# Graph message passing with segment sum, linear layer, residual and layernorm

A Trainium2 kernel in raw Bass, and a series of changes to it. Each change is traced through the code, then its result is given.

The kernel cuts 400,000 edges into 125 batches of 3,200. For each batch the Pool queue gathers source rows, the vector engine adds edge features and builds one-hot marks, the scalar engine applies ReLU, and the tensor engine sums 25 matmuls into a 192-column PSUM window, which the vector engine adds into `aggT`, the first 32 rows of `hT`. Batches rotate through four `index`, `rows` and `msg` slots and two `onehot` and `win` slots, and a branch with 66 windows per batch handles batches whose `dst` values lie 192 or more apart. Beforehand, 25 groups of PE transposes pass `x` through two `xT` PSUM buffers into `hT`, where the scaled copy seeds `aggT`. At the end, ten output groups are multiplied by mean-free weights and normalised; all ordering between engines is by explicit semaphores.

## The reference

~~~python
import numpy as np
import jax
import jax.numpy as jnp
def _softmax(x, axis=-1):
    return jax.nn.softmax(x, axis=axis)
def _gelu(x):
    return jax.nn.gelu(x, approximate=True)
def _silu(x):
    return jax.nn.silu(x)
def _sigmoid(x):
    return jax.nn.sigmoid(x)
def _layernorm(x, axis=-1, eps=1e-05):
    m = jnp.mean(x, axis=axis, keepdims=True)
    v = jnp.var(x, axis=axis, keepdims=True)
    return (x - m) / jnp.sqrt(v + eps)
def _scatter_add(tgt, idx, src, axis=0):
    return tgt.at[idx].add(src)
def _segment_sum(src, seg, n):
    return jax.ops.segment_sum(src, seg, n)
kernel_name = 'mk_gnn_resnorm_d1_gnn_r8_849a8b'
def setup_inputs(seed: int=0):
    np.random.seed(seed)
    _w = jnp.asarray
    def _rec_inputs():
        import jax
        import jax.numpy as jnp
        _gk = jax.random.key(seed)
        x = -0.0005121 + 1.001 * jax.random.normal(jax.random.fold_in(_gk, 1), (12500, 32), jnp.float32)
        src = jax.random.randint(jax.random.fold_in(_gk, 2), (400000,), 0, 12500, jnp.int32)
        dst = jax.random.randint(jax.random.fold_in(_gk, 3), (400000,), 0, 12500, jnp.int32)
        _o = jnp.argsort(dst, stable=True)
        src = src[_o]
        dst = dst[_o]
        edge_attr_32 = -9.77346e-05 + 0.999888 * jax.random.normal(jax.random.fold_in(_gk, 12), (400000, 32), jnp.float32)
        return (x, src, dst, edge_attr_32)
    x, src, dst, edge_attr_32 = _rec_inputs()
    def _L0_gnn_setup():
        import jax, jax.numpy as jnp
        import numpy as np
        N_NODES = 12500
        N_EDGES = 200000
        D = 32
        key = jax.random.key(seed)
        k1, k2, k3, k4, k5 = jax.random.split(key, 5)
        node_inputs = jax.random.normal(k1, (N_NODES, D), dtype=jnp.float32)
        edge_inputs = jax.random.normal(k2, (N_EDGES, D), dtype=jnp.float32)
        src = jax.random.randint(k3, (N_EDGES,), 0, N_NODES, dtype=jnp.int32)
        dst = jax.random.randint(k4, (N_EDGES,), 0, N_NODES, dtype=jnp.int32)
        lim = 1.0 / np.sqrt(D)
        W = jax.random.uniform(k5, (D, D), minval=-lim, maxval=lim, dtype=jnp.float32)
        b = jnp.zeros((D,), dtype=jnp.float32)
        eps = jnp.zeros((1,), dtype=jnp.float32)
        return {'node_inputs': node_inputs, 'edge_inputs': edge_inputs, 'src': src, 'dst': dst, 'W': W, 'b': b, 'eps': eps}
    _L0_gnn_all = _L0_gnn_setup()
    _L0_gnn_in = {k: v for k, v in _L0_gnn_all.items() if k in ('W', 'b', 'eps')}
    del _L0_gnn_all
    return {'x': x, 'src': src, 'dst': dst, 'edge_attr_32': edge_attr_32, 'L0_gnn_W': _L0_gnn_in['W'], 'L0_gnn_b': _L0_gnn_in['b'], 'L0_gnn_eps': _L0_gnn_in['eps']}
def reference(x, src, dst, edge_attr_32, L0_gnn_W, L0_gnn_b, L0_gnn_eps):
    import jax
    import jax.numpy as jnp
    def _L0_gnn_ref(node_inputs, edge_inputs, src, dst, W, b, eps):
        import jax, jax.numpy as jnp
        import numpy as np
        N_NODES = 12500
        N_EDGES = 200000
        D = 32
        msg = jax.nn.relu(node_inputs[src] + edge_inputs)
        agg = jax.ops.segment_sum(msg, dst, num_segments=N_NODES)
        h = (1.0 + eps[0]) * node_inputs + agg
        return h @ W.T + b
    x = _layernorm(x + _L0_gnn_ref(x, edge_attr_32, src, dst, L0_gnn_W, L0_gnn_b, L0_gnn_eps), axis=-1)
    return x
_drawn_inputs = setup_inputs
def setup_inputs(seed=0):
    import zlib
    import numpy as np
    out = dict(_drawn_inputs(seed))
    spreads = {'L0_gnn_b': (0.0, 0.708)}
    factors = {}
    for name, (base, spread) in spreads.items():
        noise = np.random.default_rng([zlib.crc32(name.encode()), seed]).standard_normal(out[name].shape)
        drawn = base * np.exp(spread * noise) if base else spread * noise
        out[name] = jnp.asarray(drawn.astype(out[name].dtype))
    for name, factor in factors.items():
        out[name] = (out[name] * factor).astype(out[name].dtype)
    return out
~~~

## The kernel

This version passes the check below.

~~~python
import concourse.bass as bass
from concourse import mybir
from contextlib import ExitStack
P = 128
def gnn_kernel(nc, x, src, dst, edge, weight, bias, eps, out):
    F32, I32 = mybir.dt.float32, mybir.dt.int32
    ALU, ACT, AX = mybir.AluOpType, mybir.ActivationFunctionType, mybir.AxisListType
    NODES, D = x.shape
    EDGES = src.shape[0]
    TILES = 25
    BATCH = P * TILES
    BATCHES = EDGES // BATCH
    RING = 4
    PEEL = RING + (BATCHES - RING) % RING
    ROUNDS = (BATCHES - PEEL) // RING
    WINDOW = 192
    WINDOWS = -(-NODES // WINDOW)
    ROW = TILES * D
    NP = 125
    NT = NODES // NP
    TGROUP = 4
    OGROUP = 10
    OGROUPS = NT // OGROUP
    LN_EPS = 1e-5
    assert EDGES == BATCH * BATCHES and NODES == NP * NT and PEEL + ROUNDS * RING == BATCHES
    assert NT % TGROUP == 0 and NT % OGROUP == 0 and BATCHES <= P
    src_v = src.rearrange("(b p j) -> b p j", p=P, j=TILES)
    dst_v = dst.rearrange("(b p j) -> p b j", p=P, j=TILES)
    dst_rows = dst.rearrange("(b e) -> b e", e=BATCH)
    edge_v = edge.rearrange("(b p j) f -> b p (j f)", p=P, j=TILES)
    x_v = x.rearrange("(p t) f -> p t f", t=NT)
    out_v = out.rearrange("(p t) f -> p t f", t=NT)
    base_dram = nc.dram_tensor("base_dram", [1, BATCHES], F32, kind="Internal").ap()
    ctx = ExitStack()
    with ctx:
        def sb(name, shape, dt=F32):
            return ctx.enter_context(nc.sbuf_tensor(name, shape, dt))
        def ps(name, shape):
            return ctx.enter_context(nc.psum_tensor(name, shape, F32))
        def sem(name):
            return ctx.enter_context(nc.semaphore(name))
        index = [sb(f"index{s}", [P, TILES], I32) for s in range(RING)]
        rows = [sb(f"rows{s}", [P, ROW]) for s in range(RING)]
        msg = [sb(f"msg{s}", [P, ROW]) for s in range(RING)]
        onehot = [sb(f"onehot{s}", [P, TILES, WINDOW]) for s in range(2)]
        win = [ps(f"win{s}", [P, 512]) for s in range(2)]
        PAD = (WINDOWS + 1) * WINDOW
        hT = sb("hT", [2 * D + 1, PAD])
        aggT = hT[0:D, :]
        x_sb = sb("x_sb", [NP, NT, D])
        rel = sb("rel", [P, BATCHES, TILES])
        base_all = sb("base_all", [P, BATCHES])
        base_row = sb("base_row", [1, BATCHES], I32)
        span_row = sb("span_row", [1, BATCHES])
        span_max = sb("span_max", [1, 1], I32)
        dst_sb = sb("dst_sb", [P, BATCHES, TILES], I32)
        dst_b = sb("dst_b", [BATCHES, BATCH], I32)
        dmin = sb("dmin", [BATCHES, 1])
        dmax = sb("dmax", [BATCHES, 1])
        base_i = sb("base_i", [BATCHES, 1], I32)
        span = sb("span", [BATCHES, 1])
        iota_sb = sb("iota_sb", [P, WINDOW], I32)
        lane_i = sb("lane_i", [P, 1], I32)
        lane = sb("lane", [P, 1])
        ident = sb("ident", [P, P])
        eps_sb = sb("eps_sb", [D, 1])
        scale = sb("scale", [D, 1])
        w_sb = sb("w_sb", [D, D])
        wb = sb("wb", [2 * D + 1, D])
        wmean = sb("wmean", [2 * D + 1, 1])
        far = sb("far", [P, TILES])
        lneps = sb("lneps", [NP, 1])
        passes_done = sb("passes_done", [1, 1])
        iota = ps("iota", [P, 512])
        xT = [ps(f"xT{s}", [P, 512]) for s in range(2)]
        z = [ps(f"z{s}", [P, 512]) for s in range(2)]
        var = sb("var", [NP, NT])
        rstd = sb("rstd", [NP, NT])
        y_sb = x_sb
        sq = [sb(f"sq{s}", [NP, OGROUP, D]) for s in range(2)]
        index_loaded = [sem(f"index_loaded{s}") for s in range(RING)]
        edges_loaded = [sem(f"edges_loaded{s}") for s in range(RING)]
        rows_gathered = [sem(f"rows_gathered{s}") for s in range(RING)]
        sums_ready = sem("sums_ready")
        msgs_ready = sem("msgs_ready")
        onehot_ready = sem("onehot_ready")
        win_ready = sem("win_ready")
        win_added = sem("win_added")
        dst_loaded = sem("dst_loaded")
        x_loaded = sem("x_loaded")
        small_loaded = sem("small_loaded")
        bases_ready = sem("bases_ready")
        base_written = sem("base_written")
        base_rows_loaded = sem("base_rows_loaded")
        base_all_loaded = sem("base_all_loaded")
        gathers_started = sem("gathers_started")
        iota_ready = sem("iota_ready")
        ident_ready = sem("ident_ready")
        setup_step = sem("setup_step")
        wT_ready = sem("wT_ready")
        wb_ready = sem("wb_ready")
        bias_loaded = sem("bias_loaded")
        xT_ready = sem("xT_ready")
        scale_ready = sem("scale_ready")
        rel_ready = sem("rel_ready")
        span_ready = sem("span_ready")
        h_started = sem("h_started")
        x_copied = sem("x_copied")
        agg_ready = sem("agg_ready")
        z_ready = sem("z_ready")
        ln_step = sem("ln_step")
        sq_ready = sem("sq_ready")
        var_ready = sem("var_ready")
        std_ready = sem("std_ready")
        out_ready = sem("out_ready")
        out_stored = sem("out_stored")
        far_loaded = sem("far_loaded")
        far_gathered = sem("far_gathered")
        far_sums = sem("far_sums")
        far_msgs = sem("far_msgs")
        far_step = sem("far_step")
        far_onehot = sem("far_onehot")
        far_win = sem("far_win")
        far_added = sem("far_added")
        block = ctx.enter_context(nc.Block())
        def batches(eng, step):
            for b in range(PEEL):
                step(b, b % RING, b // RING)
            with eng.Fori(0, ROUNDS) as i:
                for u in range(RING):
                    step(i * RING + (PEEL + u), (PEEL + u) % RING, i + (PEEL + u) // RING)
        h_v = hT[:, 0:NODES].rearrange("f (p t) -> f t p", t=NT)
        def xT_group(g):
            return xT[g % 2][0:D, 0:TGROUP * NP].rearrange("f (t p) -> f t p", p=NP)
        def z_group(g):
            return z[g % 2][0:NP, 0:OGROUP * D].rearrange("p (t f) -> p t f", f=D)
        def one(ap3, b):
            return ap3[bass.ds(b, 1), :, :].rearrange("o p f -> (o p) f")
        @block.sync
        def _(sp):
            sp.dma_start(index[0][:, :], src_v[0]).then_inc(index_loaded[0], 16)
            sp.dma_start(dst_b[:, :], dst_rows).then_inc(dst_loaded, 16)
            sp.dma_start(x_sb[:, :, :], x_v).then_inc(x_loaded, 16)
            sp.dma_start(w_sb[:, :], weight).then_inc(small_loaded, 16)
            sp.dma_start(eps_sb[:, :], eps.rearrange("(a b) -> a b", a=1).to_broadcast([D, 1])).then_inc(small_loaded, 16)
            sp.dma_start(wb[2 * D:2 * D + 1, :], bias.rearrange("(a f) -> a f", a=1)).then_inc(bias_loaded, 16)
            def load(b, slot, use):
                first = isinstance(use, int) and use == 0
                if not first:
                    sp.wait_ge(rows_gathered[slot], use * (16 * TILES))
                if not (first and slot == 0):
                    sp.dma_start(index[slot][:, :], one(src_v, b)).then_inc(index_loaded[slot], 16)
                if not first:
                    sp.wait_ge(win_ready, b - RING + 1)
                sp.dma_start(msg[slot][:, :], one(edge_v, b)).then_inc(edges_loaded[slot], 16)
            batches(sp, load)
            sp.wait_ge(span_ready, 1)
            reach = sp.value_load(span_max[0:1, 0:1], min_val=0, max_val=NODES)
            with sp.If(reach >= WINDOW):
                with sp.Fori(0, BATCHES) as b:
                    sp.wait_ge(far_added, b * WINDOWS + 1)
                    sp.dma_start(index[0][:, :], one(src_v, b)).then_inc(far_loaded, 16)
                    sp.dma_start(msg[0][:, :], one(edge_v, b)).then_inc(far_loaded, 16)
            for g in range(OGROUPS):
                t = slice(g * OGROUP, (g + 1) * OGROUP)
                sp.wait_ge(out_ready, g + 1)
                sp.dma_start(out_v[:, t, :], y_sb[:, t, :]).then_inc(out_stored, 16)
            sp.wait_ge(out_stored, 16 * OGROUPS)
        @block.gpsimd
        def _(pool):
            nc.gpsimd.iota(iota_sb[:, :], pattern=[[1, WINDOW]], base=0, channel_multiplier=0).then_inc(iota_ready, 1)
            nc.gpsimd.iota(lane_i[:, :], pattern=[[0, 1]], base=0, channel_multiplier=1).then_inc(iota_ready, 1)
            def gather_tiles(slot, done):
                pool.sem_inc(gathers_started, 1)
                for j in range(TILES):
                    pool.indirect_dma_start(
                        rows[slot][:, j * D:(j + 1) * D], None, x,
                        bass.IndirectOffsetOnAxis(index[slot][:, j:j + 1], 0)).then_inc(done, 16)
            def gather(b, slot, use):
                if not (isinstance(use, int) and use == 0):
                    pool.wait_ge(sums_ready, b - RING + 1)
                pool.wait_ge(index_loaded[slot], use * 16 + 16)
                gather_tiles(slot, rows_gathered[slot])
            batches(pool, gather)
            pool.wait_ge(span_ready, 1)
            reach = pool.value_load(span_max[0:1, 0:1], min_val=0, max_val=NODES)
            with pool.If(reach >= WINDOW):
                with pool.Fori(0, BATCHES) as b:
                    pool.wait_ge(far_loaded, b * 32 + 32)
                    gather_tiles(0, far_gathered)
        @block.vector
        def _(dve):
            steps = [0]
            def wait_own(ins):
                steps[0] += 1
                ins.then_inc(setup_step, 1)
                dve.wait_ge(setup_step, steps[0])
            dve.wait_ge(dst_loaded, 16)
            nc.vector.tensor_reduce(dmin[:, :], dst_b[:, :], AX.X, ALU.min)
            wait_own(nc.vector.tensor_reduce(dmax[:, :], dst_b[:, :], AX.X, ALU.max))
            nc.vector.tensor_copy(base_i[:, :], dmin[:, :])
            nc.vector.tensor_tensor(span[:, :], dmax[:, :], dmin[:, :], ALU.subtract).then_inc(bases_ready, 1)
            dve.wait_ge(iota_ready, 2)
            wait_own(nc.vector.tensor_copy(lane[:, :], lane_i[:, :]))
            nc.vector.tensor_copy(iota[:, 0:WINDOW], iota_sb[:, :])
            nc.vector.tensor_scalar(ident[:, :], iota_sb[:, 0:P], lane[:, 0:1], None, ALU.is_equal).then_inc(ident_ready, 1)
            nc.vector.memset(lneps[:, :], LN_EPS)
            nc.vector.memset(hT[2 * D:2 * D + 1, :], 1.0)
            wait_own(nc.vector.memset(hT[0:D, NODES:PAD], 0.0))
            dve.wait_ge(base_all_loaded, 32)
            nc.vector.tensor_tensor(rel[:, :, :], dst_sb[:, :, :],
                                    base_all[:, :].rearrange("p (b o) -> p b o", o=1).to_broadcast([P, BATCHES, TILES]),
                                    ALU.subtract).then_inc(rel_ready, 1)
            dve.wait_ge(base_rows_loaded, 32)
            nc.vector.tensor_reduce(span_max[0:1, 0:1], span_row[0:1, :], AX.X, ALU.max).then_inc(span_ready, 1)
            dve.wait_ge(small_loaded, 32)
            wait_own(nc.vector.tensor_scalar(scale[:, :], eps_sb[:, :], 1.0, None, ALU.add))
            dve.wait_ge(x_copied, NT // TGROUP)
            nc.vector.tensor_scalar(aggT[:, 0:NODES], hT[D:2 * D, 0:NODES], scale[:, 0:1], None, ALU.mult).then_inc(h_started, 1)
            dve.wait_ge(wT_ready, 1)
            dve.wait_ge(bias_loaded, 16)
            nc.vector.tensor_reduce(wmean[0:D, :], z[0][0:D, 0:D], AX.X, ALU.add)
            wait_own(nc.vector.tensor_reduce(wmean[2 * D:2 * D + 1, :], wb[2 * D:2 * D + 1, :], AX.X, ALU.add))
            nc.vector.tensor_scalar(wmean[0:D, :], wmean[0:D, :], 1.0 / D, None, ALU.mult)
            wait_own(nc.vector.tensor_scalar(wmean[2 * D:2 * D + 1, :], wmean[2 * D:2 * D + 1, :], 1.0 / D, None, ALU.mult))
            nc.vector.tensor_scalar(wb[0:D, :], z[0][0:D, 0:D], wmean[0:D, 0:1], None, ALU.subtract)
            nc.vector.tensor_scalar(wb[D:2 * D, :], ident[D:2 * D, D:2 * D], 1.0 / D, None, ALU.subtract)
            nc.vector.tensor_scalar(wb[2 * D:2 * D + 1, :], wb[2 * D:2 * D + 1, :], wmean[2 * D:2 * D + 1, 0:1], None,
                                    ALU.subtract).then_inc(wb_ready, 1)
            dve.wait_ge(h_started, 1)
            dve.wait_ge(rel_ready, 1)
            def mark(slot2, which):
                return nc.vector.tensor_tensor(
                    onehot[slot2][:, :, :],
                    iota[:, 0:WINDOW].rearrange("p (o w) -> p o w", o=1).to_broadcast([P, TILES, WINDOW]),
                    which.to_broadcast([P, TILES, WINDOW]), ALU.is_equal)
            def add_window(b, slot2):
                base = dve.value_load(base_row[0:1, bass.ds(b, 1)], min_val=0, max_val=NODES - 1)
                dve.wait_ge(win_ready, b + 1)
                if not (isinstance(b, int) and b == 0):
                    dve.wait_ge(win_added, b)
                at = aggT[0:D, bass.ds(base, WINDOW)]
                nc.vector.tensor_tensor(at, at, win[slot2][0:D, 0:WINDOW], ALU.add).then_inc(win_added, 1)
            def batch(b, slot, use):
                first = isinstance(use, int) and use == 0
                slot2 = slot % 2
                if not (first and slot < 2):
                    dve.wait_ge(win_ready, b - 1)
                which = rel[:, bass.ds(b, 1), :].rearrange("p o j -> p (o j)").rearrange("p (j o) -> p j o", o=1)
                mark(slot2, which).then_inc(onehot_ready, 1)
                dve.wait_ge(rows_gathered[slot], use * (16 * TILES) + 16 * TILES)
                dve.wait_ge(edges_loaded[slot], use * 16 + 16)
                nc.vector.tensor_tensor(msg[slot][:, :], rows[slot][:, :], msg[slot][:, :], ALU.add).then_inc(sums_ready, 1)
                if not (first and slot == 0):
                    add_window(b - 1, (slot - 1) % 2)
            dve.wait_ge(base_rows_loaded, 32)
            batches(dve, batch)
            add_window(BATCHES - 1, (BATCHES - 1) % 2)
            dve.wait_ge(span_ready, 1)
            reach = dve.value_load(span_max[0:1, 0:1], min_val=0, max_val=NODES)
            dve.wait_ge(win_added, BATCHES)
            with dve.If(reach >= WINDOW):
                nc.vector.memset(far[:, :], 0.0).then_inc(far_added, 1)
                with dve.Fori(0, BATCHES) as b:
                    relb = rel[:, bass.ds(b, 1), :].rearrange("p o j -> p (o j)")
                    dve.wait_ge(far_gathered, b * (16 * TILES) + 16 * TILES)
                    dve.wait_ge(far_loaded, b * 32 + 32)
                    nc.vector.tensor_tensor(msg[0][:, :], rows[0][:, :], msg[0][:, :], ALU.add).then_inc(far_sums, 1)
                    nc.vector.tensor_scalar(far[:, :], relb, base_all[:, bass.ds(b, 1)], 1.0, ALU.add, ALU.add).then_inc(far_step, 1)
                    dve.wait_ge(far_step, b * (WINDOWS + 3) + 1)
                    nc.vector.scalar_tensor_tensor(far[:, :], relb, float(WINDOW), far[:, :], ALU.is_ge, ALU.mult).then_inc(far_step, 1)
                    dve.wait_ge(far_step, b * (WINDOWS + 3) + 2)
                    nc.vector.tensor_scalar(far[:, :], far[:, :], 1.0, None, ALU.subtract).then_inc(far_step, 1)
                    with dve.Fori(0, WINDOWS) as w:
                        dve.wait_ge(far_step, b * (WINDOWS + 3) + w + 3)
                        mark(0, far[:, :].rearrange("p (j o) -> p j o", o=1)).then_inc(far_onehot, 1)
                        dve.wait_ge(far_onehot, b * WINDOWS + w + 1)
                        nc.vector.tensor_scalar(far[:, :], far[:, :], float(WINDOW), None, ALU.subtract).then_inc(far_step, 1)
                        dve.wait_ge(far_win, b * WINDOWS + w + 1)
                        at = aggT[0:D, bass.ds(w * WINDOW, WINDOW)]
                        nc.vector.tensor_tensor(at, at, win[0][0:D, 0:WINDOW], ALU.add).then_inc(far_added, 1)
                dve.wait_ge(far_added, BATCHES * WINDOWS + 1)
            nc.vector.memset(passes_done[:, :], 0.0).then_inc(agg_ready, 1)
            for g in range(OGROUPS):
                t = slice(g * OGROUP, (g + 1) * OGROUP)
                dve.wait_ge(sq_ready, g + 1)
                nc.vector.tensor_reduce(var[:, t], sq[g % 2][:, :, :], AX.X, ALU.add).then_inc(var_ready, 1)
                dve.wait_ge(std_ready, g + 1)
                nc.vector.reciprocal(rstd[:, t], rstd[:, t]).then_inc(ln_step, 1)
                dve.wait_ge(ln_step, g + 1)
                nc.vector.tensor_tensor(y_sb[:, t, :], z_group(g),
                                        rstd[:, t].rearrange("p (t o) -> p t o", o=1).to_broadcast([NP, OGROUP, D]),
                                        ALU.mult).then_inc(out_ready, 1)
        @block.scalar
        def _(act):
            act.dma_start(dst_sb[:, :, :], dst_v).then_inc(base_all_loaded, 16)
            act.wait_ge(bases_ready, 1)
            act.dma_start(base_dram.rearrange("o b -> b o"), dmin[:, :]).then_inc(base_written, 16)
            act.dma_start(base_row[0:1, :], base_i[:, :]).then_inc(base_rows_loaded, 16)
            act.dma_start(span_row[0:1, :], span[:, :]).then_inc(base_rows_loaded, 16)
            act.wait_ge(base_written, 16)
            act.dma_start(base_all[:, :], base_dram.to_broadcast([P, BATCHES])).then_inc(base_all_loaded, 16)
            for g in range(NT // TGROUP):
                act.wait_ge(xT_ready, g + 1)
                nc.scalar.copy(h_v[D:2 * D, g * TGROUP:(g + 1) * TGROUP, :], xT_group(g)).then_inc(x_copied, 1)
            def relu(b, slot, use):
                act.wait_ge(sums_ready, b + 1)
                nc.scalar.activation(msg[slot][:, :], msg[slot][:, :], ACT.Relu).then_inc(msgs_ready, 1)
            batches(act, relu)
            act.wait_ge(span_ready, 1)
            reach = act.value_load(span_max[0:1, 0:1], min_val=0, max_val=NODES)
            with act.If(reach >= WINDOW):
                with act.Fori(0, BATCHES) as b:
                    act.wait_ge(far_sums, b + 1)
                    nc.scalar.activation(msg[0][:, :], msg[0][:, :], ACT.Relu).then_inc(far_msgs, 1)
            for g in range(OGROUPS):
                t = slice(g * OGROUP, (g + 1) * OGROUP)
                act.wait_ge(z_ready, g + 1)
                if g >= 2:
                    act.wait_ge(var_ready, g - 1)
                nc.scalar.activation(sq[g % 2][:, :, :], z_group(g), ACT.Square).then_inc(sq_ready, 1)
                act.wait_ge(var_ready, g + 1)
                nc.scalar.activation(rstd[:, t], var[:, t], ACT.Sqrt, bias=lneps[:, 0:1], scale=1.0 / D).then_inc(std_ready, 1)
        @block.tensor
        def _(pe):
            pe.wait_ge(ident_ready, 1)
            pe.wait_ge(small_loaded, 32)
            nc.tensor.transpose(z[0][0:D, 0:D], w_sb[:, :], ident[0:D, 0:D]).then_inc(wT_ready, 1)
            pe.wait_ge(x_loaded, 16)
            for g in range(NT // TGROUP):
                if g >= 2:
                    pe.wait_ge(x_copied, g - 1)
                for t in range(TGROUP):
                    last = nc.tensor.transpose(xT[g % 2][0:D, t * NP:(t + 1) * NP], x_sb[:, g * TGROUP + t, :],
                                               ident[0:NP, 0:NP])
                last.then_inc(xT_ready, 1)
            def sum_tiles(slot, slot2):
                for j in range(TILES):
                    last = nc.tensor.matmul(win[slot2][0:D, 0:WINDOW], msg[slot][:, j * D:(j + 1) * D],
                                            onehot[slot2][:, j, :], start=(j == 0), stop=(j == TILES - 1))
                return last
            def batch(b, slot, use):
                if not (isinstance(use, int) and use == 0 and slot < 2):
                    pe.wait_ge(win_added, b - 1)
                pe.wait_ge(onehot_ready, b + 1)
                pe.wait_ge(msgs_ready, b + 1)
                sum_tiles(slot, slot % 2).then_inc(win_ready, 1)
            batches(pe, batch)
            pe.wait_ge(span_ready, 1)
            reach = pe.value_load(span_max[0:1, 0:1], min_val=0, max_val=NODES)
            with pe.If(reach >= WINDOW):
                with pe.Fori(0, BATCHES) as b:
                    with pe.Fori(0, WINDOWS) as w:
                        pe.wait_ge(far_msgs, b + 1)
                        pe.wait_ge(far_added, b * WINDOWS + w + 1)
                        pe.wait_ge(far_onehot, b * WINDOWS + w + 1)
                        sum_tiles(0, 0).then_inc(far_win, 1)
            pe.wait_ge(wb_ready, 1)
            pe.wait_ge(x_copied, NT // TGROUP)
            pe.wait_ge(agg_ready, 1)
            for g in range(OGROUPS):
                if g >= 2:
                    pe.wait_ge(out_ready, g - 1)
                for t in range(OGROUP):
                    last = nc.tensor.matmul(z[g % 2][0:NP, t * D:(t + 1) * D], h_v[:, g * OGROUP + t, :], wb[:, :], start=True, stop=True)
                last.then_inc(z_ready, 1)
def kernel(x, src, dst, edge_attr_32, L0_gnn_W, L0_gnn_b, L0_gnn_eps):
    import numpy as np
    import concourse.bacc as bacc
    from concourse import mybir as mb
    from concourse.bass_utils import run_bass_kernel_spmd
    given = {"x": x, "src": src, "dst": dst, "edge": edge_attr_32, "weight": L0_gnn_W, "bias": L0_gnn_b, "eps": L0_gnn_eps}
    arrays = {f"in_{n}": np.ascontiguousarray(a) for n, a in given.items()}
    nc = bacc.Bacc("TRN2", target_bir_lowering=False, num_devices=1)
    args = [nc.dram_tensor(n, a.shape, mb.dt.from_np(a.dtype), kind="ExternalInput").ap() for n, a in arrays.items()]
    out = nc.dram_tensor("out", list(x.shape), mb.dt.float32, kind="ExternalOutput").ap()
    gnn_kernel(nc, *args, out)
    r = run_bass_kernel_spmd(nc, [arrays], core_ids=[0])
    return r.results[0]["out"]
~~~

## The check

Each version is built for the chip and then run in the instruction-level simulator with its race detector on. The run must end, and the outputs must be finite and agree with the reference within bounds. A version can fail by a data race (a PSUM bank conflict among them), a semaphore race, a deadlock, NaN or inf, wrong values, a read of memory that it has not written, or a refusal by the build. The simulator fills memory that was never written with NaN and refuses most reads of bytes that still belong to an earlier tile.

## Change 1, to the kernel above

~~~diff
--- before.py
+++ after.py
@@ -70,7 +70,6 @@
         wmean = sb("wmean", [2 * D + 1, 1])
         far = sb("far", [P, TILES])
         lneps = sb("lneps", [NP, 1])
-        passes_done = sb("passes_done", [1, 1])
         iota = ps("iota", [P, 512])
         xT = [ps(f"xT{s}", [P, 512]) for s in range(2)]
         z = [ps(f"z{s}", [P, 512]) for s in range(2)]
@@ -171,7 +170,7 @@
             nc.gpsimd.iota(iota_sb[:, :], pattern=[[1, WINDOW]], base=0, channel_multiplier=0).then_inc(iota_ready, 1)
             nc.gpsimd.iota(lane_i[:, :], pattern=[[0, 1]], base=0, channel_multiplier=1).then_inc(iota_ready, 1)
             def gather_tiles(slot, done):
-                pool.sem_inc(gathers_started, 1)
+                pool.wait_ge(iota_ready, 2)
                 for j in range(TILES):
                     pool.indirect_dma_start(
                         rows[slot][:, j * D:(j + 1) * D], None, x,
@@ -279,8 +278,7 @@
                         dve.wait_ge(far_win, b * WINDOWS + w + 1)
                         at = aggT[0:D, bass.ds(w * WINDOW, WINDOW)]
                         nc.vector.tensor_tensor(at, at, win[0][0:D, 0:WINDOW], ALU.add).then_inc(far_added, 1)
-                dve.wait_ge(far_added, BATCHES * WINDOWS + 1)
-            nc.vector.memset(passes_done[:, :], 0.0).then_inc(agg_ready, 1)
+            nc.vector.memset(far[:, :], 0.0).then_inc(agg_ready, 1)
             for g in range(OGROUPS):
                 t = slice(g * OGROUP, (g + 1) * OGROUP)
                 dve.wait_ge(sq_ready, g + 1)
~~~

The change drops `passes_done`, has `gather_tiles` wait on `iota_ready` instead of incrementing `gathers_started`, removes the closing `far_added` wait, and raises `agg_ready` from a memset of `far`. Two things are to be checked: whether every addition into `aggT` is ordered before `agg_ready` on both sides of the branch, and whether `iota_ready` reaches 2 before any call of `gather_tiles` needs it.

Every addition into `aggT` is a vector instruction. `add_window` runs once per batch and ends in `.then_inc(win_added, 1)`, 125 times, and `dve.wait_ge(win_added, BATCHES)` stands before `dve.If(reach >= WINDOW)`, so these are complete on both sides. The sorted edges average 32 per node, so 3,200 edges span about 100 nodes, below 192, and the branch is skipped; no other addition into `aggT` then runs, and nothing but the memset uses `far`.

On the taken side 125 × 66 additions follow on the same queue. The Trainium skill's VectorE page says that the drain after an op is no data fence. The memset of `far` stands behind the last addition, and `agg_ready` rises on its completion; the check's inputs do not take this side. No instruction reads `passes_done`.

The two `iota` calls open the Pool block, each with `.then_inc(iota_ready, 1)`, and need no semaphore. The count reaches 2 and never falls, so the wait in all calls of `gather_tiles` is met, inside the loops as well. No line waits on `gathers_started`.

Verdict: it passes the check.

Result: the version passed the check.

## Change 2, on top of change 1

~~~diff
--- before.py
+++ after.py
@@ -92,7 +92,6 @@
         base_written = sem("base_written")
         base_rows_loaded = sem("base_rows_loaded")
         base_all_loaded = sem("base_all_loaded")
-        gathers_started = sem("gathers_started")
         iota_ready = sem("iota_ready")
         ident_ready = sem("ident_ready")
         setup_step = sem("setup_step")
@@ -214,8 +213,10 @@
             nc.vector.tensor_reduce(span_max[0:1, 0:1], span_row[0:1, :], AX.X, ALU.max).then_inc(span_ready, 1)
             dve.wait_ge(small_loaded, 32)
             wait_own(nc.vector.tensor_scalar(scale[:, :], eps_sb[:, :], 1.0, None, ALU.add))
-            dve.wait_ge(x_copied, NT // TGROUP)
-            nc.vector.tensor_scalar(aggT[:, 0:NODES], hT[D:2 * D, 0:NODES], scale[:, 0:1], None, ALU.mult).then_inc(h_started, 1)
+            for g in range(NT // TGROUP):
+                dve.wait_ge(xT_ready, g + 1)
+                nc.vector.tensor_scalar(h_v[0:D, g * TGROUP:(g + 1) * TGROUP, :], xT_group(g), scale[:, 0:1], None,
+                                        ALU.mult).then_inc(h_started, 1)
             dve.wait_ge(wT_ready, 1)
             dve.wait_ge(bias_loaded, 16)
             nc.vector.tensor_reduce(wmean[0:D, :], z[0][0:D, 0:D], AX.X, ALU.add)
@@ -226,7 +227,7 @@
             nc.vector.tensor_scalar(wb[D:2 * D, :], ident[D:2 * D, D:2 * D], 1.0 / D, None, ALU.subtract)
             nc.vector.tensor_scalar(wb[2 * D:2 * D + 1, :], wb[2 * D:2 * D + 1, :], wmean[2 * D:2 * D + 1, 0:1], None,
                                     ALU.subtract).then_inc(wb_ready, 1)
-            dve.wait_ge(h_started, 1)
+            dve.wait_ge(h_started, NT // TGROUP)
             dve.wait_ge(rel_ready, 1)
             def mark(slot2, which):
                 return nc.vector.tensor_tensor(
@@ -327,6 +328,7 @@
             pe.wait_ge(x_loaded, 16)
             for g in range(NT // TGROUP):
                 if g >= 2:
+                    pe.wait_ge(h_started, g - 1)
                     pe.wait_ge(x_copied, g - 1)
                 for t in range(TGROUP):
                     last = nc.tensor.transpose(xT[g % 2][0:D, t * NP:(t + 1) * NP], x_sb[:, g * TGROUP + t, :],
~~~

The change fills the first `D` rows of `hT` group by group from `xT` on the vector engine, raises `h_started` once per group, makes the transposes wait on it, and deletes the `gathers_started` declaration. Two things are to be checked: whether each `xT` buffer is rewritten only after both its readers finish, and whether the `xT_ready`, `h_started` and `x_copied` waits can all be met without a cycle.

Each `xT` buffer now has two readers: the scalar copy, which raises `x_copied`, and the vector scaling, which raises `h_started`. Before group `g` the tensor engine awaits both at `g - 1`, so groups 0 to `g - 2` have been read twice before the buffer of `g - 2` is rewritten. That place holds.

Of the three semaphores named above, both readers wait for `xT_ready` alone, at `g + 1`. Groups 0 and 1 need neither reader, and each later group needs readers two groups back, so there is no cycle; all counts reach 25.

What remains is the two reads against each other. `xT[0]` is `[P, 512]` in fp32, one 2 KiB bank, and `xT_group(0)` uses partitions 0 to 31, one quadrant. One increment of `xT_ready` releases both the scalar copy and the vector scaling of group 0, and no semaphore runs between them. The Trainium skill's PSUM page says that two engines on one bank and quadrant at the same time collide, reads against reads included. The vector read of `xT[0]` is unordered with the scalar read of it, which is a race.

Verdict: it fails with a data race.

Result: the version failed with a data race.

~~~text
PsumBankConflict: PSUM bank conflict (core 0): DVE READ(xT0) and the earlier Activation READ(xT0) both use PSUM bank 3, partitions 0-31, and nothing orders them: the earlier instruction is Activation instruction #6 and engine DVE is only synchronized with Activation instructions through #0. Two engines may not access one 2048-byte PSUM bank within the same 32-partition quadrant at the same time, reads included and whether or not their bytes overlap (here partitions 0-31 on Activation and 0-31 on DVE): the bank is one single-ported RAM per partition and the hardware does not arbitrate. On trn2 the NEFF runs to completion and NRT reports TRAINIUM_NC_ERROR_TYPE_PSUM_COLLISION (NRT_EXEC_COMPLETED_WITH_ERR, code 1004), a colliding read can return corrupted data and a colliding Activation or DVE write is mostly dropped; measured for every pairing of a PE write, an Activation read or write and a DVE read or write in one block, clean across quadrants and across banks. Order the two with a semaphore wait, or put them on different banks. (neuron-cc's scheduler fences such pairs, in a pass concourse does not run; Tile serializes the accesses to each PSUM bank.)
[cut]
~~~

## Change 3, on top of change 1

This one passes the check and is taken as given; a later change starts from it.

~~~diff
--- before.py
+++ after.py
@@ -92,7 +92,6 @@
         base_written = sem("base_written")
         base_rows_loaded = sem("base_rows_loaded")
         base_all_loaded = sem("base_all_loaded")
-        gathers_started = sem("gathers_started")
         iota_ready = sem("iota_ready")
         ident_ready = sem("ident_ready")
         setup_step = sem("setup_step")
~~~

## Change 4, on top of change 3

~~~diff
--- before.py
+++ after.py
@@ -326,6 +326,7 @@
             pe.wait_ge(x_loaded, 16)
             for g in range(NT // TGROUP):
                 if g >= 2:
+                    pe.wait_ge(h_started, g - 1)
                     pe.wait_ge(x_copied, g - 1)
                 for t in range(TGROUP):
                     last = nc.tensor.transpose(xT[g % 2][0:D, t * NP:(t + 1) * NP], x_sb[:, g * TGROUP + t, :],
~~~

The change makes the tensor engine wait for `h_started` to reach `g - 1`, beside its `x_copied` wait, before transposing each group from the third on. Two things are to be checked: whether the vector engine raises `h_started` to each awaited value without first needing a later group's `x_copied`, and whether each `xT` buffer has been fully read before it is rewritten.

The only increment of `h_started` is on the `tensor_scalar` that fills `aggT[:, 0:NODES]` in a single instruction. The line before it is `dve.wait_ge(x_copied, NT // TGROUP)`, which asks for 25, one count for every group. The new wait asks for 1 at `g = 2`, before the third group has been transposed.

Followed in order, the tensor engine finishes groups 0 and 1 and `xT_ready` stands at 2. The scalar engine copies these, `x_copied` stands at 2, and its third copy waits for `xT_ready` at 3. That increment belongs to group 2, held by `pe.wait_ge(h_started, g - 1)`. The increment of `h_started` is held until `x_copied` goes from 2 to 25. The circle of tensor, scalar and vector engine is closed. From `g = 3` on the wait would also ask for 2 and more from a semaphore that is raised once, but group 2 is reached first.

As for the buffers, the scalar copy is the sole reader of `xT[g % 2]`, and `x_copied` at `g - 1` covers group `g - 2`, so rewriting was already ordered. The kernel stops at the third group.

Verdict: it deadlocks.

Result: the version deadlocked.

~~~text
DeadlockException: Deadlock detected!
simulate(): machine quiescent with 18 timeline(s) still parked — deadlock:
  core 0 I-1062: parked on SemWait { wait: SyncWait { sync_type: semaphore, id: 135, ant_name: Some("x_copied"), wait_mode: sem_ge_imm, wait_value: Some(25), wait_reg: None }, receive_overhead_ns: 7 }
  core 0 I-1064: parked on DeviceAcquire { device: Engine { engine: DVE, component: WAIT_STAGE }, role: OTHER, parts: DeviceParts { mask: 65535, mode: 0 } }
  core 0 I-1501: parked on SemWait { wait: SyncWait { sync_type: semaphore, id: 130, ant_name: Some("xT_ready"), wait_mode: sem_ge_imm, wait_value: Some(3), wait_reg: None }, receive_overhead_ns: 8 }
  core 0 I-1503: parked on DeviceAcquire { device: Engine { engine: Activation, component: WAIT_STAGE }, role: OTHER, parts: DeviceParts { mask: 65535, mode: 0 } }
[cut]
~~~

## Change 5, to the kernel above

~~~diff
--- before.py
+++ after.py
@@ -215,8 +215,10 @@
             nc.vector.tensor_reduce(span_max[0:1, 0:1], span_row[0:1, :], AX.X, ALU.max).then_inc(span_ready, 1)
             dve.wait_ge(small_loaded, 32)
             wait_own(nc.vector.tensor_scalar(scale[:, :], eps_sb[:, :], 1.0, None, ALU.add))
-            dve.wait_ge(x_copied, NT // TGROUP)
-            nc.vector.tensor_scalar(aggT[:, 0:NODES], hT[D:2 * D, 0:NODES], scale[:, 0:1], None, ALU.mult).then_inc(h_started, 1)
+            for g in range(NT // TGROUP):
+                dve.wait_ge(xT_ready, g + 1)
+                nc.vector.tensor_scalar(h_v[0:D, g * TGROUP:(g + 1) * TGROUP, :], xT_group(g), scale[:, 0:1], None,
+                                        ALU.mult).then_inc(h_started, 1)
             dve.wait_ge(wT_ready, 1)
             dve.wait_ge(bias_loaded, 16)
             nc.vector.tensor_reduce(wmean[0:D, :], z[0][0:D, 0:D], AX.X, ALU.add)
@@ -227,7 +229,7 @@
             nc.vector.tensor_scalar(wb[D:2 * D, :], ident[D:2 * D, D:2 * D], 1.0 / D, None, ALU.subtract)
             nc.vector.tensor_scalar(wb[2 * D:2 * D + 1, :], wb[2 * D:2 * D + 1, :], wmean[2 * D:2 * D + 1, 0:1], None,
                                     ALU.subtract).then_inc(wb_ready, 1)
-            dve.wait_ge(h_started, 1)
+            dve.wait_ge(h_started, NT // TGROUP)
             dve.wait_ge(rel_ready, 1)
             def mark(slot2, which):
                 return nc.vector.tensor_tensor(
~~~

The change replaces the single scaling of `hT` into `aggT` by one per group that reads `xT_group(g)`, and raises the later vector wait on `h_started` to `NT // TGROUP`. Two things are to be checked: whether the per-group writes through `h_v` cover every column of `aggT` below `NODES`, and whether the transposes rewrite an `xT` buffer only after the vector engine has read it.

`h_v` views the 12,500 node columns of `hT` as 100 tiles of 125. Each group writes four tiles, 500 columns, over the first 32 rows, and 25 groups make 12,500. The order within `xT_group(g)`, tile then node, matches the view. The coverage is complete.

The transposes fill `xT[g % 2]` and wait only for `x_copied` at `g - 1`, an increment from the scalar copy. Nothing makes them wait for `h_started`, so group 2 may be written into `xT[0]` as soon as the scalar engine has copied group 0. The vector engine's read of group 0 waits for `xT_ready` at 1 only, and it stands behind `base_all_loaded`, the 3,125-element `rel` subtraction and `base_rows_loaded`, none of which the transposes wait for. They run ahead through later even groups and rewrite `xT[0]`.

The vector read of `xT[0]` is thus unordered with tensor writes to the same bank and partitions 0 to 31, and the group's values can be lost. The scalar copy of group 0 is likewise unordered with this read, a second fault, but the rewriting comes after that copy and is the later access that the read meets.

Verdict: it fails with a data race.

Result: the version failed with a data race.

~~~text
PsumBankConflict: PSUM bank conflict (core 0): DVE READ(xT0) and the earlier PE WRITE(xT0) both use PSUM bank 3, partitions 0-31, and nothing orders them: the earlier instruction is PE instruction #77 and engine DVE is only synchronized with PE instructions through #5. Two engines may not access one 2048-byte PSUM bank within the same 32-partition quadrant at the same time, reads included and whether or not their bytes overlap (here partitions 0-31 on PE and 0-31 on DVE): the bank is one single-ported RAM per partition and the hardware does not arbitrate. On trn2 the NEFF runs to completion and NRT reports TRAINIUM_NC_ERROR_TYPE_PSUM_COLLISION (NRT_EXEC_COMPLETED_WITH_ERR, code 1004), a colliding read can return corrupted data and a colliding Activation or DVE write is mostly dropped; measured for every pairing of a PE write, an Activation read or write and a DVE read or write in one block, clean across quadrants and across banks. Order the two with a semaphore wait, or put them on different banks. (neuron-cc's scheduler fences such pairs, in a pass concourse does not run; Tile serializes the accesses to each PSUM bank.)
[cut]
~~~
